# A change to a kernel

A Trainium2 kernel in raw Bass. Each change is traced through the code before it is run; then its result is given, and at the end why.

## The inputs

From the reference program:

~~~python
kernel_name = 'mk_gnn_preln_d2_gnn_r8_38e143'
~~~

The reference program's inputs, by name, type and shape:

~~~text
x: float32 [6250, 256]
src: int32 [100000]
dst: int32 [100000]
edge_attr_64: float32 [100000, 64]
edge_type_8: int32 [100000]
L0_gnn_G: float32 [256, 64]
L0_gnn_Wi: float32 [256, 256]
L0_gnn_bi: float32 [256]
L0_gnn_Wj: float32 [256, 256]
L0_gnn_bj: float32 [256]
L0_gnn_res_w1: float32 [3, 256, 256]
L0_gnn_res_b1: float32 [3, 256]
L0_gnn_res_w2: float32 [3, 256, 256]
L0_gnn_res_b2: float32 [3, 256]
L0_gnn_Wv: float32 [256, 256]
L0_gnn_bv: float32 [256]
L1_gnn_W_rel: float32 [3, 8, 256, 256]
L1_gnn_W_root: float32 [3, 256, 256]
L1_gnn_bias: float32 [3, 256]
~~~

## The kernel

This version passes the check below. Parts that the changes do not touch are left out, as marked.

~~~python
from contextlib import ExitStack
import concourse.bass as bass
from concourse import mybir
P = 128
N, E, D, RBF, REL, LAYERS, RES = 6250, 100000, 256, 64, 8, 3, 3
NT = -(-N // P)
NPAD = NT * P
TAILROWS = N - (NT - 1) * P
COLS = E // P // 4 * 4
REST = E - COLS * P
KC = COLS + 4
PIECE = 20
# ... lines 13 to 18 left out
SC, SW = 7 * P, 8 * P
# ... lines 20 to 26 left out
def wait(eng, sem, value):
    if not isinstance(value, int):
        eng.wait_ge(sem, value)
        if eng.engine in (mybir.EngineType.Activation, mybir.EngineType.DVE, mybir.EngineType.Pool):
            eng.nop(nofuse=True)
    elif value > 0:
        eng.wait_ge(sem, value)
class Sort:
# ... lines 35 to 38 left out
    def switch(self, pe, done):
        p, nc = self.p, self.p.nc
        pe.wait_ge(self.segment, done)
        for m in range(7):
            last = nc.tensor.transpose(p.wide[:, m * P:(m + 1) * P], p.Z[:, m * P:(m + 1) * P], p.ident[:, :])
# ... lines 44 to 51 left out
    def substep(self, dve, seg, i):
# ... lines 53 to 63 left out
            d = 1 << (n - 1 - i)
            if k < 7:
                a, o = (b[:, 0:SC].rearrange("p (g up h two d) -> p g up h two d", up=2, two=2, d=d, h=(1 << k) // (2 * d))
                        for b in (self.cur, out))
                self.exchange(a[:, :, 0, :, 0, :], a[:, :, 0, :, 1, :], o[:, :, 0, :, 0, :], o[:, :, 0, :, 1, :])
                last = self.exchange(a[:, :, 1, :, 0, :], a[:, :, 1, :, 1, :], o[:, :, 1, :, 1, :], o[:, :, 1, :, 0, :])
            else:
                a, o = cut(self.cur, SC, d), cut(out, SC, d)
                last = self.exchange(a[:, :, 0, :], a[:, :, 1, :], o[:, :, 0, :], o[:, :, 1, :])
        elif seg % 2 and i == 0:
            k = 8 + (seg - 1) // 2
            d = 1 << (k - 8)
            cols = SW if k > 14 else SC
            a, o, e = cut(p.wide, cols, d), cut(out, cols, d), p.E[:, 0:cols // 2].rearrange("p (g d) -> p g d", d=d)
            if k < 17:
                nc.vector.tensor_scalar(e[:, 0::2, :], a[:, 0::2, 1, :], -1.0, None, ALU.mult)
                self.stepped(dve, nc.vector.tensor_scalar(e[:, 1::2, :], a[:, 1::2, 0, :], -1.0, None, ALU.mult))
                wait(dve, self.step, self.steps)
                self.exchange(a[:, 0::2, 0, :], e[:, 0::2, :], o[:, 0::2, 0, :], o[:, 0::2, 1, :])
                last = self.exchange(a[:, 1::2, 1, :], e[:, 1::2, :], o[:, 1::2, 0, :], o[:, 1::2, 1, :])
            else:
                self.stepped(dve, nc.vector.tensor_scalar(e, a[:, :, 0, :], -1.0, None, ALU.mult))
                wait(dve, self.step, self.steps)
                last = self.exchange(a[:, :, 1, :], e, o[:, :, 0, :], o[:, :, 1, :])
        elif i == 0:
            d = P // 2
            a, o, e = cut(p.wide, SC, d), cut(out, SC, d), p.E[:, 0:SC // 2].rearrange("p (g d) -> p g d", d=d)
            self.stepped(dve, nc.vector.tensor_copy(e, a[:, :, 1, :]))
            wait(dve, self.step, self.steps)
            last = self.exchange(a[:, :, 0, :], e, o[:, :, 0, :], o[:, :, 1, :])
        else:
            d = (1 << (8 + (seg - 1) // 2 - 8 - i)) if seg % 2 else (P // 2 >> i)
            cols = SW if seg % 2 and 2 * d > P else SC
            a, o = cut(self.cur, cols, d), cut(out, cols, d)
            last = self.exchange(a[:, :, 0, :], a[:, :, 1, :], o[:, :, 0, :], o[:, :, 1, :])
        if out is p.Z:
            last.then_inc(self.segment, 1)
        else:
            self.stepped(dve, last)
        self.cur = out
    def listed(self, dve, seg):
        dve.wait_ge(self.turned, seg)
        self.stepped(dve, self.p.nc.vector.tensor_copy(self.p.E[:, 0:SC], self.p.wide[:, 0:SC]))
        wait(dve, self.step, self.steps)
class Program:
    def __init__(self, nc, ctx, a):
        self.nc, self.ctx, self.a = nc, ctx, a
        f32, i32, u8 = mybir.dt.float32, mybir.dt.int32, mybir.dt.uint8
        self.f32, self.i32, self.u8 = f32, i32, u8
        def sb(name, shape, dt=f32):
            return ctx.enter_context(nc.sbuf_tensor(name, shape, dt))
        self.xj_table = nc.dram_tensor("xj_table", [NPAD, D], f32, kind="Internal").ap()
        self.edges = nc.dram_tensor("edges", [E + P, FW], f32, kind="Internal").ap()
        self.xr = [nc.dram_tensor(f"xr{i}", [NPAD * REL, D], f32, kind="Internal").ap() for i in range(2)]
        self.X = sb("X", [P, NT * D])
        self.V = sb("V", [P, (NT + 1) * D])
        self.WT = sb("WT", [P, 9 * 512])
        self.R0 = sb("R0", [P, 2 * REL * D])
        self.GT = sb("GT", [P, D])
        self.bias9 = sb("bias9", [P, D])
        self.bcol = sb("bcol", [P, LAYERS * 2])
        self.b1, self.b1neg, self.b2 = (sb(n, [P, 2 * RES]) for n in ("b1", "b1neg", "b2"))
        self.roots = sb("roots", [P, LAYERS * 512])
        self.rows = sb("rows", [P, NCH], i32)
        self.node = sb("node", [P, NCH])
        self.flag_s, self.flag_d = sb("flag_s", [1, HALVES], i32), sb("flag_d", [1, HALVES], i32)
        self.iota = sb("iota", [P, P])
        self.ident = sb("ident", [P, P])
        self.ones = sb("ones", [P, P])
        self.lane = sb("lane", [P, 1])
        self.sign = sb("sign", [P, 1])
        self.epsc = sb("epsc", [P, 1])
        self.cnt = sb("cnt", [P, NT])
        self.padi = sb("padi", [P, NT], i32)
        self.padf = sb("padf", [P, NT])
        self.padm = sb("padm", [P, NT], u8)
        self.padkey = [sb(f"padkey{i}", [P, NT], i32) for i in range(2)]
        self.arena = sb("arena", [P, ADDR])
        self.at = 0
        K = [self.part(SW) for _ in range(4)]
# ... lines 144 to 152 stand in the diff
        assert self.at <= ADDR, self.at
        return self.arena[:, self.at - n:self.at]
    def sem(self, name):
        return self.ctx.enter_context(self.nc.semaphore(name))
    def count_step(self, dve, g, key, eq, counted):
        ALU = mybir.AluOpType
        wait(dve, counted, g - 1)
        self.nc.vector.tensor_scalar(eq[g % 2], key, self.iota[:, g:g + 1], 0.0, ALU.is_equal, ALU.add,
                                     accum_out=self.cnt[:, g:g + 1]).then_inc(counted, 1)
    def pads(self, dve, totals, ready, steps, keys):
        nc, ALU = self.nc, mybir.AluOpType
        dve.wait_ge(ready, 1)
        nc.vector.tensor_scalar(self.padi[:, :], totals, float(P - 1), None, ALU.add).then_inc(steps, 1)
        wait(dve, steps, 1)
        nc.vector.tensor_scalar(self.padi[:, :], self.padi[:, :], 7, 7, ALU.logical_shift_right,
                                ALU.logical_shift_left).then_inc(steps, 1)
        wait(dve, steps, 2)
        nc.vector.tensor_scalar(self.padf[:, :], self.padi[:, :], float(P), None, ALU.max).then_inc(steps, 1)
        wait(dve, steps, 3)
        nc.vector.scalar_tensor_tensor(self.padm[:, :], self.padf[:, :], self.lane[:, 0:1], totals, ALU.subtract,
                                       ALU.is_gt).then_inc(steps, 1)
        wait(dve, steps, 4)
        nc.vector.copy_predicated(self.K0[:, KC:KC + NT], self.padm[:, :], keys.bitcast(self.f32)).then_inc(steps, 1)
        wait(dve, steps, 5)
        nc.vector.tensor_scalar(self.K0[:, 0:SC], self.K0[:, 0:SC], self.sign[:, 0:1], None, ALU.mult).then_inc(steps, 1)
        wait(dve, steps, 6)
    def tile_flags(self, dve, flag, steps, base):
        nc, ALU = self.nc, mybir.AluOpType
        t_i, t_f, ne = self.Z[0:1, 0:NCH + 1].bitcast(self.i32), self.K0[0:1, 0:NCH + 1], self.K1[0:1, 0:NCH]
        key = self.E[0:1, 0:NCH + 1].bitcast(self.i32)
        nc.vector.tensor_scalar(t_i, key, 24, 63, ALU.logical_shift_right, ALU.bitwise_and).then_inc(steps, 1)
        wait(dve, steps, base + 1)
        nc.vector.tensor_copy(t_f, t_i).then_inc(steps, 1)
        wait(dve, steps, base + 2)
        nc.vector.tensor_tensor(ne, t_f[:, 0:NCH], t_f[:, 1:NCH + 1], ALU.not_equal).then_inc(steps, 1)
        wait(dve, steps, base + 3)
        nc.vector.scalar_tensor_tensor(ne, t_f[:, 0:NCH], 1.0, ne, ALU.add, ALU.mult).then_inc(steps, 1)
        wait(dve, steps, base + 4)
        four = ne.rearrange("p (h c) -> p h c", c=4)
        two = t_f[:, 0:NCH // 2].rearrange("p (c h) -> p c h", c=2)
        for k in range(2):
            nc.vector.scalar_tensor_tensor(two[:, k, :], four[:, :, 2 * k + 1], 64.0, four[:, :, 2 * k], ALU.mult,
                                           ALU.add).then_inc(steps, 1)
        wait(dve, steps, base + 6)
        nc.vector.scalar_tensor_tensor(flag[:, :], two[:, 1, :], 4096.0, two[:, 0, :], ALU.mult, ALU.add).then_inc(steps, 1)
        wait(dve, steps, base + 7)
    def join_stats(self, dve, stats, mean, var, tmp, sem, base):
        nc, ALU = self.nc, mybir.AluOpType
        s6 = stats.rearrange("p (t c) -> p t c", c=6)
        nc.vector.tensor_tensor(tmp, s6[:, :, 1], s6[:, :, 4], ALU.subtract).then_inc(sem, 1)
        nc.vector.tensor_tensor(mean, s6[:, :, 1], s6[:, :, 4], ALU.add).then_inc(sem, 1)
        wait(dve, sem, base + 2)
        nc.vector.scalar_tensor_tensor(tmp, tmp, D / 4.0, tmp, ALU.mult, ALU.mult).then_inc(sem, 1)
        nc.vector.tensor_scalar(mean, mean, 0.5, None, ALU.mult).then_inc(sem, 1)
        nc.vector.tensor_tensor(var, s6[:, :, 2], s6[:, :, 5], ALU.add).then_inc(sem, 1)
        wait(dve, sem, base + 5)
        nc.vector.tensor_tensor(var, var, tmp, ALU.add).then_inc(sem, 1)
        wait(dve, sem, base + 6)
        nc.vector.tensor_scalar(var, var, 1.0 / D, None, ALU.mult).then_inc(sem, 1)
        wait(dve, sem, base + 7)
    def prepare(self):
        nc, a, f32, i32 = self.nc, self.a, self.f32, self.i32
        ALU, ACT = mybir.AluOpType, mybir.ActivationFunctionType
        ds, bank = bass.ds, self.bank
        X, V, WT, R0, bias9 = self.X, self.V, self.WT, self.R0, self.bias9
        sem = self.sem
        s_pad, s_c = sem("p_pad"), sem("p_consts")
        s_x, s_ix, s_w, s_b = sem("p_x"), sem("p_indices"), sem("p_weights"), sem("p_biases")
        s_wt, s_wc = sem("p_transposed"), sem("p_wt_copied")
        s_ip, s_st, s_agg, s_ln, s_exp, s_nw = (sem("p_index_prep"), sem("p_stats"), sem("p_aggr"), sem("p_lnvar"),
                                                sem("p_rstd0"), sem("p_newton"))
        s_cnt, s_tot, s_pads, s_flag = sem("p_counted"), sem("p_totals"), sem("p_pads"), sem("p_flags")
        s_h, s_e, s_l = sem("p_h"), sem("p_exp"), sem("p_log")
        s_xs, s_tr, s_xst, s_mm, s_out = (sem("p_xs"), sem("p_xs_transposed"), sem("p_xst"), sem("p_projected"),
                                          sem("p_outputs"))
        s_ab, s_e2, s_l2 = sem("p_abs"), sem("p_exp2"), sem("p_log2")
        s_xjo = sem("p_xj_rows")
        s_wr = [sem(f"p_xj_written{i}") for i in range(3)]
        s_fl = [sem(f"p_f_loaded{i}") for i in range(2)]
        s_ts = [sem(f"p_edges_written{i}") for i in range(2)]
        s_rp, s_zr, s_sg = sem("p_repacked"), sem("p_zero_rows"), sem("p_sign")
# ... lines 234 to 236 left out
        dst = self.roots[:, 0:KC].bitcast(i32)
# ... lines 238 to 241 left out
        eq = [V[:, 5120 + k * KC:5120 + k * KC + KC // 4].bitcast(self.u8) for k in range(2)]
# ... lines 243 to 254 left out
        raw = [V[:, m * 512:(m + 1) * 512] for m in range(9)]
        rawg = V[:, 9 * 512:9 * 512 + D]
# ... lines 257 to 259 left out
        with nc.Block() as block:
            @block.gpsimd
            def _(eng):
# ... lines 263 to 273 left out
                for buf in (self.K0, self.K1, self.Z, self.E):
                    nc.gpsimd.iota(buf[:, SC:SW].bitcast(i32), pattern=[[0, P]], base=BIG, channel_multiplier=0).then_inc(s_c, 1)
# ... lines 276 to 282 left out
                nc.gpsimd.memset(self.ident[:, :], 0.0).then_inc(s_c, 1)
                nc.gpsimd.memset(self.ones[:, :], 1.0).then_inc(s_c, 1)
                nc.gpsimd.memset(self.epsc[:, :], EPS).then_inc(s_c, 1)
                nc.gpsimd.memset(V[:, NT * D:(NT + 1) * D], 0.0).then_inc(s_c, 1)
# ... lines 287 to 289 left out
                wait(eng, s_c, 20)
                nc.gpsimd.affine_select(out=self.ident[:, :], in_=self.ident[:, :], compare_op=ALU.not_equal, fill=1.0, base=0,
                                        pattern=[[-1, P]], channel_multiplier=1).then_inc(s_c, 1)
                wait(eng, s_ix, 16 * 9)
                for k in range(NPIECE + 1):
                    p = k % 2
                    wait(eng, s_fl[p], 16 * (k // 2 + 1) if k < NPIECE else 16 * (k // 2 + 2))
                    wait(eng, s_ts[p], 16 * (k // 2))
                    n = PIECE if k < NPIECE else 2
                    out = ts[p].rearrange("p (c w) -> p c w", w=FW)[:, 0:n, :]
                    nc.gpsimd.tensor_copy(out[:, :, 0:RBF], fs[p].rearrange("p (c r) -> p c r", r=RBF)[:, 0:n, :]).then_inc(s_rp, 1)
                    nc.gpsimd.tensor_copy(out[:, :, RBF].bitcast(i32), dst[:, k * PIECE:k * PIECE + n]).then_inc(s_rp, 1)
            @block.sync
            def _(sp):
# ... lines 304 to 329 left out
                for k in range(NPIECE + 1):
                    sp.wait_ge(s_rp, 2 * k + 2)
# ... lines 332 to 347 left out
            def _(act):
# ... lines 349 to 368 left out
                for m in range(9):
                    wait(act, s_wt, m + 1)
                    nc.scalar.activation(WT[:, m * 512:(m + 1) * 512], bank[m % 4][:, :], ACT.Copy).then_inc(s_wc, 1)
                wait(act, s_wt, 10)
                nc.scalar.activation(self.GT[:, :], bank[1][:, 0:D], ACT.Copy).then_inc(s_wc, 1)
# ... lines 374 to 389 left out
                def turned(t):
                    wait(act, s_tr, t + 1)
                    wait(act, s_mm, t - 1)
                    nc.scalar.activation(xst[t % 2], bank[t % 2][:, 0:D], ACT.Copy).then_inc(s_xst, 1)
# ... lines 394 to 419 left out
            def _(pe):
                pe.wait_ge(s_w, 16 * 11)
                pe.wait_ge(s_c, 21)
                for m in range(9):
                    wait(pe, s_wc, m - 3)
                    for kh in range(2):
                        for nh in range(2):
                            last = nc.tensor.transpose(bank[m % 4][:, kh * D + nh * P:kh * D + nh * P + P],
                                                       raw[m][:, nh * D + kh * P:nh * D + kh * P + P], self.ident[:, :])
                    last.then_inc(s_wt, 1)
                pe.wait_ge(s_wc, 6)
                for nh in range(2):
                    last = nc.tensor.transpose(bank[1][:, nh * P:(nh + 1) * P], rawg[:, nh * P:(nh + 1) * P], self.ident[:, :])
# ... lines 433 to 437 left out
                def front(t, p):
                    pe.wait_ge(s_xs, t + 1)
                    wait(pe, s_xst, t - 1)
                    for h in range(2):
                        last = nc.tensor.transpose(bank[p][:, h * P:(h + 1) * P], xsb[p][:, h * P:(h + 1) * P], self.ident[:, :])
                    last.then_inc(s_tr, 1)
                def back(t, p):
# ... lines 445 to 447 left out
                    for mh in range(2):
                        o = out[:, mh * P:(mh + 1) * P]
                        nc.tensor.matmul(o, bias9[:, mh * P:(mh + 1) * P], self.ident[:, 0:1].to_broadcast([P, P]),
                                         start=(mh == 0), stop=False, skip_group_check=True)
                        for k in range(2):
                            nc.tensor.matmul(o, WT[:, k * D + mh * P:k * D + mh * P + P], xst[p][:, k * P:(k + 1) * P],
                                             start=False, stop=True, skip_group_check=True)
                    o = out[:, D:2 * D]
                    nc.tensor.matmul(o, self.ident[:, 1:2].to_broadcast([P, P]), bias9[:, :], start=False, stop=False,
                                     skip_group_check=True)
                    for k in range(2):
                        last = nc.tensor.matmul(o, xst[p][:, k * P:(k + 1) * P], WT[:, 512 + k * D:512 + (k + 1) * D],
                                                start=False, stop=True, skip_group_check=True)
# ... lines 461 to 469 left out
            def _(dve):
# ... lines 471 to 474 left out
                nc.vector.tensor_copy(self.wide[:, SC:SW], self.K0[:, SC:SW]).then_inc(s_ip, 1)
# ... lines 476 to 493 left out
                nc.vector.scalar_tensor_tensor(eidc, src, float(REL), typ, ALU.mult, ALU.add).then_inc(s_ip, 1)
# ... lines 495 to 528 left out
                def back(t, p):
# ... lines 530 to 533 left out
                    nc.vector.scalar_tensor_tensor(V[:, t * D:(t + 1) * D], bank[2 + p][:, 0:D], 0.0, lb[p][:, 0:D],
# ... lines 535 to 558 left out
    def flags(self, pe, table, q):
        word = pe.value_load(table[0:1, bass.ds(q, 1)], min_val=0, max_val=(1 << 24) - 1)
        return [((word >> (6 * k)) & 63).with_bounds(min_val=0, max_val=NT) for k in range(4)]
    def interactions(self):
        nc, f32, i32 = self.nc, self.f32, self.i32
        ALU, ACT = mybir.AluOpType, mybir.ActivationFunctionType
        ds, bank, sem = bass.ds, self.bank, self.sem
        V = self.V
# ... lines 567 to 571 left out
        fT = [self.roots[:, k * 4 * P:(k + 1) * 4 * P] for k in range(2)]
        eq = [self.roots[:, 1024 + k * KC // 4:1024 + (k + 1) * KC // 4].bitcast(self.u8) for k in range(2)]
# ... lines 574 to 580 left out
        with nc.Block() as block:
            @block.gpsimd
            def _(eng):
                nc.gpsimd.iota(self.K0[:, KC:SC].bitcast(i32), pattern=[[0, SC - KC]], base=DUMMY + E,
                               channel_multiplier=1).then_inc(s_init, 1)
                def filters(g):
                    for k in range(8):
                        H, j = 2 * g + k // 4, k % 4
                        if j == 0:
                            wait(eng, s_tr, H - 8 + 1)
                            wait(eng, s_msg, 2 * (H - 8) + 2)
                        eng.indirect_dma_start(out=FR[H % 8][:, j * FW:(j + 1) * FW], out_offset=None, in_=self.edges,
                                               in_offset=bass.IndirectOffsetOnAxis(ap=self.eid[:, 4 * H + j:4 * H + j + 1], axis=0),
                                               bounds_check=E + P - 1, oob_is_err=False).then_inc(s_fr[H % 8], 16)
                def atoms(g):
                    for k in range(8):
                        H, j = 2 * g + k // 4, k % 4
                        if j == 0:
                            wait(eng, s_fr[H % 8], 64 * (H // 8 + 1))
                            wait(eng, s_msg, 2 * (H - 4) + 2)
                        eng.indirect_dma_start(out=xj[H % 4][:, j * D:(j + 1) * D], out_offset=None, in_=self.xj_table,
# ... lines 602 to 610 left out
            def _(pe):
                def seed(t):
                    nc.tensor.matmul(bank[0][:, 0:D], self.ident[:, :], V[:, ds(t * D, D)], start=True, stop=True,
                                     skip_group_check=True)
                def transposes(i, h):
# ... lines 616 to 618 left out
                    pe.nop(nofuse=True)
                    for c in range(4):
                        last = nc.tensor.transpose(bank[1 + h % 2 * 3][0:RBF, c * P:(c + 1) * P],
                                                   FR[k][:, c * FW:c * FW + RBF], self.ident[:, :])
                    last.then_inc(s_tr, 1)
                def body(i, last=False, sorting=None):
                    for h in range(8):
# ... lines 626 to 630 left out
                        for pr in range(2):
                            wait(pe, s_msg, 16 * i + 2 * h + pr - 1)
                            for j in range(2):
                                mm = nc.tensor.matmul(bank[2 + pr][:, j * D:(j + 1) * D],
                                                      fT[h % 2][0:RBF, (2 * pr + j) * P:(2 * pr + j + 1) * P],
                                                      self.GT[0:RBF, :], start=(j == 0), stop=True,
                                                      skip_group_check=True)
# ... lines 638 to 640 left out
                        for c in range(4):
# ... lines 642 to 644 left out
                            for mh in range(2):
                                mm = nc.tensor.matmul(bank[0][:, mh * P:(mh + 1) * P],
                                                      msg[pr % 4][:, c % 2 * D + mh * P:c % 2 * D + (mh + 1) * P],
                                                      hot[h % 4][:, c * P:(c + 1) * P], start=False, stop=True,
                                                      skip_group_check=True)
# ... lines 650 to 655 left out
                with pe.Fori(1, 3) as i:
# ... lines 657 to 660 left out
                with pe.Fori(4, 14) as i:
                    body(i, sorting=i - 4)
                sort.switch(pe, len(SEGS))
                with pe.Fori(14, BODIES - 1) as i:
# ... lines 665 to 667 left out
            def _(act):
                with act.Fori(0, NT) as t:
                    wait(act, s_tile, t + 1)
                    nc.scalar.activation(V[:, ds(t * D, D)], bank[0][:, 0:D], ACT.Copy).then_inc(s_taken, 1)
# ... lines 672 to 726 left out
    def finish(self):
        nc, f32, i32 = self.nc, self.f32, self.i32
        ALU, ACT = mybir.AluOpType, mybir.ActivationFunctionType
        ds, bank, sem = bass.ds, self.bank, self.sem
        X, V, WT, R0, bias9 = self.X, self.V, self.WT, self.R0, self.bias9
# ... lines 732 to 734 left out
        xts = part(1024)
        xro = [part(REL * D) for _ in range(2)]
# ... lines 737 to 746 left out
        xr2 = self.xr[0].rearrange("(n r) d -> n (r d)", r=REL)
        NBLK = -(-NT // 4)
        tiles = lambda b: min(4, NT - 4 * b) if isinstance(b, int) else 4
        with nc.Block() as block:
            @block.sync
            def _(sp):
                for k in range(2):
                    sp.dma_start(R0[:, k * REL * D:(k + 1) * REL * D].rearrange("p (r d) -> p r d", d=D),
                                 self.a["L1_gnn_W_rel"][0, :, k * P:(k + 1) * P, :].rearrange("r p d -> p r d")).then_inc(s_rel0, 16)
                for k in range(LAYERS):
                    sp.dma_start(self.roots[:, k * 512:(k + 1) * 512].rearrange("p (h d) -> p h d", h=2),
                                 self.a["L1_gnn_W_root"][k, :, :].rearrange("(h p) d -> p h d", p=P)).then_inc(s_rel0, 16)
                def write(b):
                    for j in range(tiles(b)):
# ... lines 761 to 763 left out
                        sp.dma_start(xr2[ds(t * P, P), :], xro[j % 2]).then_inc(s_wr[j % 2], 16)
                with sp.Fori(0, NBLK - 1) as b:
                    write(b)
                write(NBLK - 1)
# ... lines 768 to 770 left out
            def _(pe):
                def layer(b, m, src, done):
                    n = tiles(b) * P
                    for mh in range(2):
                        o = bank[mh][:, 0:n]
                        for k in range(2):
                            last = nc.tensor.matmul(o, WT[:, m * 512 + k * D + mh * P:m * 512 + k * D + mh * P + P], src(k),
                                                    start=(k == 0), stop=True, skip_group_check=True)
                    last.then_inc(done, 1)
                def transform(b, j):
                    t = 4 * b + j
                    pe.wait_ge(s_xt, t + 1)
                    for c in range(4):
# ... lines 784 to 787 left out
                        for k in range(2):
                            last = nc.tensor.matmul(bank[4 + c][:, :], xts[:, j * D + k * P:j * D + (k + 1) * P],
                                                    R0[:, k * REL * D + c * 512:k * REL * D + (c + 1) * 512],
                                                    start=(k == 0), stop=(k == 1))
                        last.then_inc(s_mr, 1)
                def chain(b, before):
                    nb = tiles(b)
                    vb = V[:, ds(4 * b * D, nb * D)].rearrange("p (t k n) -> p k t n", k=2, n=P)
                    for r in range(RES):
# ... lines 797 to 799 left out
                        layer(b, 2 + r, lambda k: vb[:, k, :, :], s_m1)
# ... lines 801 to 807 left out
                    for j in range(nb):
# ... lines 809 to 813 left out
                        nc.tensor.matmul(o, self.ident[:, 8:9].to_broadcast([P, P]), bias9[:, :], start=True, stop=False,
                                         skip_group_check=True)
                        for k in range(2):
                            last = nc.tensor.matmul(o, H[:, k * 512 + j * P:k * 512 + (j + 1) * P],
                                                    WT[:, 8 * 512 + k * D:8 * 512 + (k + 1) * D], start=False, stop=True,
                                                    skip_group_check=True)
                        last.then_inc(s_n, 1)
                    for j in range(nb):
# ... lines 822 to 825 left out
                        for k in range(2):
                            last = nc.tensor.transpose(bank[2 + j % 2][:, D + k * P:D + (k + 1) * P],
                                                       t1[:, j * D + k * P:j * D + (k + 1) * P], self.ident[:, :])
                        last.then_inc(s_t2, 1)
                for r in range(RES):
                    for mh in range(2):
                        for k in range(2):
                            m = (5 + r) * 512 + k * D + mh * P
                            last = nc.tensor.matmul(bank[7][:, 2 * r + mh:2 * r + mh + 1], WT[:, m:m + P],
                                                    self.b1[:, 2 * r + k:2 * r + k + 1], start=(r == mh == k == 0), stop=True,
                                                    skip_group_check=True)
# ... lines 837 to 840 left out
                with pe.Fori(2, NBLK - 1) as b:
                    chain(b, b - 1)
                chain(NBLK - 1, NBLK - 2)
                for j in range(tiles(NBLK - 1)):
                    transform(NBLK - 1, j)
            @block.scalar
            def _(act):
                nc.scalar.preload_act_table_set("natural_log_exp_and_others")
                def evac(b, j):
# ... lines 850 to 852 left out
                    for c in (0, 2):
                        wait(act, s_mr, 4 * t + c + 1)
                        nc.scalar.activation(xro[j % 2][:, c * 512:(c + 1) * 512], bank[4 + c][:, :], ACT.Copy).then_inc(s_ea, 1)
                def chain(b, before):
                    nb = tiles(b)
                    n = nb * P
                    for r in range(RES):
# ... lines 860 to 863 left out
                        for mh in range(2):
                            nc.scalar.activation(t1[:, mh * 512:mh * 512 + n], bank[mh][:, 0:n], ACT.Abs,
                                                 bias=self.b1[:, 2 * r + mh:2 * r + mh + 1]).then_inc(s_abs, 1)
# ... lines 867 to 875 left out
                    vb = V[:, ds(4 * b * D, nb * D)].rearrange("p (t k n) -> p k t n", k=2, n=P)
                    both = t1.rearrange("p (k n) -> p k n", k=2)[:, :, 0:n]
                    nc.scalar.activation(both.rearrange("p k (t n) -> p k t n", n=P), vb, ACT.Abs).then_inc(s_abs, 1)
# ... lines 879 to 891 left out
                    for j in range(nb):
                        nc.scalar.activation(t1[:, j * D:(j + 1) * D], X[:, ds((4 * b + j) * D, D)], ACT.Relu,
                                             bias=rst[:, 4 + j:5 + j], scale=rst[:, j:j + 1]).then_inc(s_h2, 1)
                    for j in range(nb):
                        t = 4 * b + j
                        wait(act, s_xt, t + 1)
                        nc.scalar.activation(V[:, ds(t * D, D)], xts[:, j * D:(j + 1) * D], ACT.Copy).then_inc(s_vt, 1)
                chain(0, None)
                chain(1, 0)
                with act.Fori(2, NBLK - 1) as b:
                    chain(b, b - 1)
                chain(NBLK - 1, NBLK - 2)
                for j in range(tiles(NBLK - 1)):
                    evac(NBLK - 1, j)
            @block.vector
            def _(dve):
# ... lines 908 to 914 left out
                def chain(b, before):
                    nb = tiles(b)
                    n = nb * P
                    vb = V[:, ds(4 * b * D, nb * D)].rearrange("p (t k n) -> p k t n", k=2, n=P)
                    for r in range(RES):
# ... lines 920 to 924 left out
                        for mh in range(2):
                            last = nc.vector.scalar_tensor_tensor(H[:, mh * 512:mh * 512 + n], bank[mh][:, 0:n],
                                                                  self.b1neg[:, 2 * r + mh:2 * r + mh + 1],
                                                                  t1[:, mh * 512:mh * 512 + n], ALU.max, ALU.add)
                        last.then_inc(s_h, 1)
                        if before is not None and r < tiles(before):
                            evac(before, r)
                        wait(dve, s_m2, RES * b + r + 1)
                        for mh in range(2):
                            last = nc.vector.scalar_tensor_tensor(vb[:, mh, :, :],
                                                                  bank[mh][:, 0:n].rearrange("p (t n) -> p t n", n=P),
                                                                  self.b2[:, 2 * r + mh:2 * r + mh + 1], vb[:, mh, :, :],
                                                                  ALU.add, ALU.add)
                        last.then_inc(s_v, 1)
                    wait(dve, s_v, RES * b + RES)
                    wait(dve, s_log, 4 * b + 4)
                    for mh in range(2):
                        last = nc.vector.scalar_tensor_tensor(H[:, mh * 512:mh * 512 + n].rearrange("p (t n) -> p t n", n=P),
                                                              vb[:, mh, :, :], 0.0,
                                                              t1[:, mh * 512:mh * 512 + n].rearrange("p (t n) -> p t n", n=P),
                                                              ALU.max, ALU.add)
                    last.then_inc(s_h, 1)
                    if before is not None:
                        evac(before, 3)
                    for j in range(nb):
                        t = 4 * b + j
                        wait(dve, s_n, t + 1)
                        xt = X[:, ds(t * D, D)]
                        nc.vector.tensor_tensor(xt, xt, bank[2 + j % 2][:, 0:D], ALU.add).then_inc(s_x, 1)
                        wait(dve, s_x, t + 1)
                        nc.vector.bn_stats(rst[:, 24 + 6 * j:30 + 6 * j], xt).then_inc(s_st, 1)
                    wait(dve, s_st, 4 * b + nb)
                    self.join_stats(dve, rst[:, 24:24 + 6 * nb], rst[:, 8:8 + nb], rst[:, 12:12 + nb], rst[:, 20:20 + nb],
                                    s_ag, 7 * b)
                    r_, q_, w_ = rst[:, 0:nb], rst[:, 4:4 + nb], rst[:, 16:16 + nb]
                    wait(dve, s_r0, b + 1)
                    nc.vector.tensor_tensor(w_, r_, r_, ALU.mult).then_inc(s_nw, 1)
                    wait(dve, s_nw, 5 * b + 1)
                    nc.vector.scalar_tensor_tensor(w_, rst[:, 12:12 + nb], EPS, w_, ALU.add, ALU.mult).then_inc(s_nw, 1)
                    wait(dve, s_nw, 5 * b + 2)
                    nc.vector.tensor_scalar(w_, w_, -0.5, 1.5, ALU.mult, ALU.add).then_inc(s_nw, 1)
                    wait(dve, s_nw, 5 * b + 3)
                    nc.vector.tensor_tensor(r_, r_, w_, ALU.mult).then_inc(s_nw, 1)
                    wait(dve, s_nw, 5 * b + 4)
                    nc.vector.scalar_tensor_tensor(q_, rst[:, 8:8 + nb], -1.0, r_, ALU.mult, ALU.mult).then_inc(s_nw, 1)
                    if before is not None:
                        wait(dve, s_mr, 16 * before + 16)
                        wait(dve, s_vt, 4 * b)
                    for j in range(nb):
                        t = 4 * b + j
                        wait(dve, s_t2, t + 1)
                        nc.vector.tensor_copy(xts[:, j * D:(j + 1) * D], bank[2 + j % 2][:, D:2 * D]).then_inc(s_xt, 1)
                nc.vector.tensor_scalar(self.b1neg[:, :], self.b1[:, :], -1.0, None, ALU.mult).then_inc(s_c1, 1)
                wait(dve, s_c0, 1)
                nc.vector.tensor_tensor(self.b2[:, :], self.b2[:, :], bank[7][:, 0:2 * RES], ALU.add).then_inc(s_c1, 1)
                wait(dve, s_c1, 2)
                chain(0, None)
                chain(1, 0)
                with dve.Fori(2, NBLK - 1) as b:
                    chain(b, b - 1)
                chain(NBLK - 1, NBLK - 2)
                for j in range(tiles(NBLK - 1)):
                    evac(NBLK - 1, j)
    def relational_layer(self, l):
        nc, a, f32, i32 = self.nc, self.a, self.f32, self.i32
        ALU, ACT = mybir.AluOpType, mybir.ActivationFunctionType
        ds, bank, sem = bass.ds, self.bank, self.sem
        X, V = self.X, self.V
        last_layer = l == LAYERS - 1
        self.at = 0
        ring = [self.part(4 * D) for _ in range(8)]
        hot = [self.WT[:, k * 4 * P:(k + 1) * 4 * P] for k in range(8)]
        xro = [self.part(REL * D) for _ in range(2)]
        xts = self.part(D)
        roots = [self.roots[:, 512 * k:512 * (k + 1)] for k in range(LAYERS)]
        rel = self.R0[:, :]
        table = self.xr[l % 2]
        nxt = self.xr[(l + 1) % 2].rearrange("(n r) d -> n (r d)", r=REL)
        nm = f"r{l}_"
        s_in = self.s_in
        def arrived(body):
# ... lines 1006 to 1011 stand in the diff
            s_w, s_ea = sem(nm + "weights"), sem(nm + "rel_out")
            s_wr = [sem(f"{nm}written{i}") for i in range(2)]
        with nc.Block() as block:
            @block.sync
            def _(sp):
                if not last_layer:
                    for k in range(2):
                        sp.dma_start(rel[:, k * REL * D:(k + 1) * REL * D].rearrange("p (r d) -> p r d", d=D),
                                     a["L1_gnn_W_rel"][l + 1, :, k * P:(k + 1) * P, :].rearrange("r p d -> p r d")).then_inc(s_w, 16)
                    def write(t, p):
                        sp.wait_ge(s_ea, 4 * t + 15)
                        sp.dma_start(nxt[ds(t * P, P), :], xro[p]).then_inc(s_wr[p], 16)
                    with sp.Fori(0, NT // 2) as i:
                        write(2 * i, 0)
                        write(2 * i + 1, 1)
                    write(NT - 1, 0)
                    sp.wait_ge(s_wr[0], 16 * (NT - NT // 2))
                    sp.wait_ge(s_wr[1], 16 * (NT // 2))
                    sp.wait_ge(s_w, 32)
                else:
                    G = 7
                    with sp.Fori(0, NT // G - 1) as i:
                        sp.wait_ge(s_res, i + 1)
                        sp.dma_start(a["out"][ds(i * G * P, G * P), :].rearrange("(t p) d -> p t d", p=P),
                                     X[:, ds(i * G * D, G * D)].rearrange("p (t d) -> p t d", d=D)).then_inc(s_out, 16)
                    sp.wait_ge(s_res, NT // G)
                    sp.dma_start(a["out"][(NT - G) * P:(NT - 1) * P, :].rearrange("(t p) d -> p t d", p=P),
                                 X[:, (NT - G) * D:(NT - 1) * D].rearrange("p (t d) -> p t d", d=D)).then_inc(s_out, 16)
                    sp.dma_start(a["out"][(NT - 1) * P:N, :], X[0:TAILROWS, (NT - 1) * D:NT * D]).then_inc(s_out, 16)
                    sp.wait_ge(s_out, 16 * (NT // G + 1))
            @block.gpsimd
            def _(eng):
                for c in range(NCH):
                    H, j = divmod(c, 4)
                    if j == 0:
                        wait(eng, s_agg, 4 * (H - 8) + 4)
                    eng.indirect_dma_start(out=ring[H % 8][:, j * D:(j + 1) * D], out_offset=None, in_=table,
                                           in_offset=bass.IndirectOffsetOnAxis(ap=self.rows[:, c:c + 1], axis=0),
                                           bounds_check=N * REL - 1, oob_is_err=False).then_inc(s_in[H % 8], 16)
# ... lines 1051 to 1056 stand in the diff
                                            self.node[:, 4 * H:4 * H + 4].unsqueeze(2).to_broadcast([P, 4, P]),
                                            ALU.is_equal).then_inc(s_hot, 1)
                if last_layer:
                    G = 7
                    wait(dve, s_kept, NT + 2)
                    with dve.Fori(0, NT // G) as i:
                        xg = X[:, ds(i * G * D, G * D)]
                        nc.vector.tensor_tensor(xg, xg, V[:, ds(i * G * D, G * D)], ALU.add).then_inc(s_res, 1)
            @block.scalar
            def _(act):
                def take(t):
                    wait(act, s_tile, t + 1)
                    for mh in range(2):
                        last = nc.scalar.activation(V[:, ds(t * D + mh * P, P)], bank[0][:, mh * P:(mh + 1) * P], ACT.Relu,
                                                    bias=self.bcol[:, 2 * l + mh:2 * l + mh + 1])
                    last.then_inc(s_taken, 1)
                def out(t, p):
                    if last_layer:
                        wait(act, s_mr, t + 1)
                        wait(act, s_xt, t + 2)
                        nc.scalar.activation(V[:, ds(t * D, D)], bank[1][:, 0:D], ACT.Copy).then_inc(s_kept, 1)
                        return
                    for c in range(4):
                        wait(act, s_mr, 4 * t + c + 1)
                        if c == 0:
                            if not isinstance(t, int):
                                wait(act, s_wr[p], 8 * (t - p))
                            elif t >= 2:
                                wait(act, s_wr[p], 16 * (t // 2))
                        nc.scalar.activation(xro[p][:, c * 512:(c + 1) * 512], bank[4 + c][:, :], ACT.Copy).then_inc(s_ea, 1)
                def hand(t):
                    wait(act, s_taken, t + 1)
                    nc.scalar.activation(xts, V[:, ds(t * D, D)], ACT.Copy).then_inc(s_xt, 1)
                def tile(t, p):
# ... lines 1091 to 1096 stand in the diff
                hand(0)
                tile(1, 1)
                tile(2, 0)
                tile(3, 1)
                with act.Fori(2, NT // 2) as i:
                    tile(2 * i, 0)
                    tile(2 * i + 1, 1)
                tile(NT - 1, 0)
                out(NT - 1, 0)
# ... lines 1106 to 1116 stand in the diff
                        pe.wait_ge(s_kept, t2)
                        for k in range(2):
# ... lines 1119 to 1131 stand in the diff
                with pe.Fori(0, BODIES) as i:
                    for h in range(8):
                        fl = self.flags(pe, self.flag_d, BODY // 4 * i + h)
                        pe.wait_ge(s_hot, 8 * i + h + 1)
                        pe.wait_ge(s_in[h], arrived(i + 1))
                        for c in range(4):
                            for mh in range(2):
                                mm = nc.tensor.matmul(bank[0][:, mh * P:(mh + 1) * P],
                                                      ring[h][:, c * D + mh * P:c * D + (mh + 1) * P],
                                                      hot[h][:, c * P:(c + 1) * P], start=False, stop=True,
                                                      skip_group_check=True)
                            mm.then_inc(s_agg, 1)
                            self.tile_end(pe, fl[c], BODY * i + 4 * h + c, s_agg, s_tile, s_taken, seed, use)
                use(NT + 1)
    def skewed(self, eng, front, back):
        front(0, 0)
        front(1, 1)
        back(0, 0)
        front(2, 0)
        back(1, 1)
        with eng.Fori(1, NT // 2) as i:
            front(2 * i + 1, 1)
            back(2 * i, 0)
            front(2 * i + 2, 0)
            back(2 * i + 1, 1)
        back(NT - 1, 0)
def build(nc, a):
    with ExitStack() as ctx:
        p = Program(nc, ctx, a)
        p.prepare()
        p.interactions()
        p.finish()
        for l in range(LAYERS):
            p.relational_layer(l)
_INS = ["x", "src", "dst", "edge_attr_64", "edge_type_8", "L0_gnn_G", "L0_gnn_Wi", "L0_gnn_bi", "L0_gnn_Wj",
        "L0_gnn_bj", "L0_gnn_res_w1", "L0_gnn_res_b1", "L0_gnn_res_w2", "L0_gnn_res_b2", "L0_gnn_Wv", "L0_gnn_bv",
        "L1_gnn_W_rel", "L1_gnn_W_root", "L1_gnn_bias"]
def kernel(**inputs):
    import numpy as _np
    import concourse.bacc as _bacc
    from concourse import mybir as _mybir
    from concourse.bass_utils import run_bass_kernel_spmd as _run
    nc = _bacc.Bacc("TRN2", target_bir_lowering=False, num_devices=1)
    arrays, args = {}, {}
    for name in _INS:
        x = _np.ascontiguousarray(inputs[name])
        arrays[f"in_{name}_dram"] = x
        args[name] = nc.dram_tensor(f"in_{name}_dram", x.shape, _mybir.dt.from_np(x.dtype), kind="ExternalInput").ap()
    args["out"] = nc.dram_tensor("out_0_dram", (N, D), _mybir.dt.float32, kind="ExternalOutput").ap()
    build(nc, args)
    r = _run(nc, [arrays], core_ids=[0])
    return r.results[0]["out_0_dram"]
~~~

## The check

Each version is built for the chip and then run in the instruction-level simulator with its race detector on. The run must end, and the outputs must be finite and agree with the reference within bounds. A version can fail by a data race, a semaphore race, a deadlock, NaN or inf, wrong values, a read of memory that it has not written, or a refusal by the build. The simulator fills memory that was never written with NaN and refuses most reads of bytes that still belong to an earlier tile. The race detector takes semaphore waits and drains, with what follows from them, as order. Queue order serves between TensorE's matmuls and transposes, except in the row-tile case below; on another engine it does not order a compute instruction's write after an earlier compute instruction's read, whatever the distance. It also counts as data races, when nothing orders them, two engines on one PSUM bank and 32-partition quadrant, reads included; two matmuls from different row tiles of one tiling mode into one bank and quadrant; and two Pool instructions in which different Q7 cores both read or both write the same 16 partitions, the cores being counted from each operand's start partition. A wait on an engine's compute instruction covers its earlier compute instructions. Most reads of SBUF or PSUM bytes last written under another tensor's name are refused, padding included.

## Change 1, to the kernel above

~~~diff
--- before.py
+++ after.py
@@ -144,9 +144,10 @@
         self.K0, self.K1, self.Z, self.E = K
         self.dkey = self.part(KC).bitcast(i32)
         self.shared = self.at
-        self.wide = ctx.enter_context(nc.psum_tensor("wide", [P, SW], f32))
-        self.bank = [ctx.enter_context(nc.psum_tensor(f"bank{i}", [P, 512], f32)) for i in range(6)]
-        self.bank += [self.wide[:, k * 512:(k + 1) * 512] for k in range(2)]
+        self.bank = [ctx.enter_context(nc.psum_tensor(f"bank{i}", [P, 512], f32)) for i in range(4)]
+        self.upper = ctx.enter_context(nc.psum_tensor("upper", [P, 2048], f32))
+        self.bank += [self.upper[:, k * 512:(k + 1) * 512] for k in range(4)]
+        self.wide = self.upper[:, 1024:2048]
         self.s_in = [self.sem(f"gathered{k}") for k in range(8)]
     def part(self, n):
         self.at += n
@@ -1006,6 +1007,16 @@
             return 64 * (body + BODIES * l)
         s_hot, s_agg, s_tile, s_taken = sem(nm + "hot"), sem(nm + "agg"), sem(nm + "tile"), sem(nm + "taken")
         s_xt, s_mr = sem(nm + "xt"), sem(nm + "rel")
+        s_rp, s_re = sem(nm + "root_products"), [sem(nm + "roots_kept" + k) for k in ("_dve", "_act")]
+        NBLK = -(-NT // 4)
+        def block_of(b):
+            n = min(4, NT - 4 * b)
+            return n * P, V[:, 4 * b * D:(4 * b + n) * D].rearrange("p (t k n) -> p k t n", k=2, n=P)
+        def keep(eng, copy, mh):
+            for b in range(NBLK):
+                n, vb = block_of(b)
+                wait(eng, s_rp, b + 1)
+                copy(vb[:, mh, :, :], bank[1 + b % 2 * 3 + mh][:, 0:n].rearrange("p (t n) -> p t n", n=P)).then_inc(s_re[mh], 1)
         if last_layer:
             s_kept, s_res, s_out = sem(nm + "kept"), sem(nm + "residual"), sem(nm + "out")
         else:
@@ -1051,6 +1062,7 @@
             @block.vector
             def _(dve):
                 iota = self.iota[:, :].unsqueeze(1).to_broadcast([P, 4, P])
+                keep(dve, nc.vector.tensor_copy, 0)
                 for H in range(HALVES):
                     wait(dve, s_agg, 4 * (H - 8) + 4)
                     nc.vector.tensor_tensor(hot[H % 8].rearrange("p (c n) -> p c n", n=P), iota,
@@ -1091,6 +1103,7 @@
                     take(t)
                     out(t - 1, 1 - p)
                     hand(t)
+                keep(act, lambda out, in_: nc.scalar.activation(out, in_, ACT.Copy), 1)
                 act.sem_inc(s_xt, 1)
                 act.sem_inc(s_kept if last_layer else s_ea, 2 if last_layer else 11)
                 take(0)
@@ -1106,11 +1119,20 @@
             @block.tensor
             def _(pe):
                 def seed(t):
+                    nc.tensor.matmul(bank[0][:, 0:D], self.ident[:, :], V[:, ds(t * D, D)], start=True, stop=True,
+                                     skip_group_check=True)
+                def root_products():
+                    for b in range(NBLK):
+                        n, vb = block_of(b)
+                        for mh in range(2):
+                            wait(pe, s_re[mh], b - 1)
+                            for k in range(2):
+                                last = nc.tensor.matmul(bank[1 + b % 2 * 3 + mh][:, 0:n],
+                                                        roots[l][:, k * D + mh * P:k * D + mh * P + P], vb[:, k, :, :],
+                                                        start=(k == 0), stop=(k == 1))
+                        last.then_inc(s_rp, 1)
                     for mh in range(2):
-                        for k in range(2):
-                            nc.tensor.matmul(bank[0][:, mh * P:(mh + 1) * P], roots[l][:, k * D + mh * P:k * D + mh * P + P],
-                                             V[:, ds(t * D + k * P, P)], start=(mh == 0 and k == 0), stop=True,
-                                             skip_group_check=True)
+                        pe.wait_ge(s_re[mh], NBLK)
                 def use(t2):
                     pe.wait_ge(s_xt, t2)
                     if last_layer:
@@ -1119,13 +1141,14 @@
                             last = nc.tensor.transpose(bank[1][:, k * P:(k + 1) * P], xts[:, k * P:(k + 1) * P], self.ident[:, :])
                         last.then_inc(s_mr, 1)
                         return
-                    for c in range(4):
+                    pe.nop(nofuse=True)
+                    with pe.Fori(0, 4) as c:
                         pe.wait_ge(s_ea, 4 * t2 + c)
                         for k in range(2):
-                            last = nc.tensor.matmul(bank[4 + c][:, :], xts[:, k * P:(k + 1) * P],
-                                                    rel[:, k * REL * D + c * 512:k * REL * D + (c + 1) * 512],
-                                                    start=(k == 0), stop=(k == 1))
+                            last = nc.tensor.matmul(self.upper[:, ds(c * 512, 512)], xts[:, k * P:(k + 1) * P],
+                                                    rel[:, ds(k * REL * D + c * 512, 512)], start=(k == 0), stop=(k == 1))
                         last.then_inc(s_mr, 1)
+                root_products()
                 if not last_layer:
                     pe.wait_ge(s_w, 32)
                 seed(0)
~~~

### Trace

1. The diff, hunk by hunk.
- PSUM: `bank` 0 to 3 stay single tensors; a new `upper` [P, 2048] gives banks 4 to 7; `wide` becomes columns 1024:2048 of `upper`.
- New semaphores `s_rp`, `s_re[0]`, `s_re[1]` per layer, with helpers `block_of` and `keep`.
- DVE runs `keep(..., 0)` before the hot loop.
- ACT runs `keep(..., 1)` before its `sem_inc` lines.
- PE: `seed` becomes one identity matmul from V into bank 0; `root_products` uses banks 1, 2, 4, 5 and rewrites V through `keep`.
- `use`: the four-way Python loop becomes `pe.Fori(0, 4)` with register offsets into `upper` and `rel`, after a `nop`.

2. PSUM space and names. Before: `wide` 2 banks plus 6. Now: 4 plus `upper` at 2048 × 4 = 8192 bytes, 4 banks. The total is 8 banks, 16 KiB, exactly the size of PSUM. Bank 6 is `upper[:, 1024:1536]` and bank 7 is `upper[:, 1536:2048]`, which are `wide` halves 0 and 1, so the old aliasing is kept. `wide` is now an access pattern instead of a tensor. The printed uses, such as `p.wide[:, m * P:(m + 1) * P]`, `self.wide[:, SC:SW]` and `cut(p.wide, ...)`, slice it or send it where K0-type patterns also go (`cut(self.cur, ...)`). SW = 1024, so the top slice ends at column 2048 of `upper`. The body of `cut` is left out. All bytes of banks 4 to 7 now carry one name, so no read meets a foreign name.

3. Does `root_products` compute the former seeds? Formerly `bank[0][:, mh*P..]` = sum over k of `roots[l][k*D+mh*P].T @ V[t*D+k*P..]`. Now the moving operand is `vb[:, k, :, :]`, [P, 4, 128], where element (k, t, n) sits at V column (4b+t)*256 + k*128 + n. The stationary slice is identical. `keep` writes `vb[:, mh, :, :]`, column (4b+t)*256 + mh*128 + n. `seed(t)` then computes ident.T @ V[:, t*D:(t+1)*D], giving columns mh*128+n as before. The numbers agree apart from fp32 rounding.

4. Shapes. NT = 49, so NBLK = 13. Blocks 0 to 11 have n = 512; block 12 has one tile, n = 128, V columns 12288:12544. Output `bank[..][:, 0:n]` is at most 2 KiB, one bank. The copy splits it into [P, t, 128], matching the destination. `finish` uses the same form of moving operand in `layer`. PSUM read by DVE and ACT into fp32 SBUF is legal.

5. Is V overwritten while its products still need it? `keep` at b waits `s_rp` >= b+1, and the increment sits on the last of the block's four matmuls (mh = 1, k = 1). TensorE matmuls complete in program order, so both mh products have read both k halves. DVE writes half 0 and ACT half 1, which are disjoint. The in-place update holds.

6. Bank reuse. b = 0: banks 1, 2, no wait. b = 1: banks 4, 5, wait value 0. b = 2: banks 1, 2 after `s_re[mh]` >= 1, which is the copy of block 0. b = 7: banks 4, 5 after >= 6, the copy of block 5. b = 12: banks 1, 2 after >= 11, the copy of block 10. Each wait names the exact earlier reader. While PE fills one pair, DVE reads bank 1 or 4 and ACT bank 2 or 5. Could DVE and ACT be on one bank? `1 + b % 2 * 3 + mh` gives {1, 4} against {2, 5}, never shared.

7. Progress. PE produces block 0 and 1 without waits; DVE and ACT need `s_rp` 1, 2; PE block 2 needs `s_re` 1. Neither consumer waits on anything else first: the DVE hot loop and the ACT `sem_inc` lines come after `keep`, and PE reaches `s_w`, `s_hot` and `s_in` only after `root_products`. SP's weight loads and the Pool gathers' first eight rounds need nothing from these. There is no cycle.

8. V afterwards. The seeds read V written by DVE and ACT; PE has passed `pe.wait_ge(s_re[mh], NBLK)` for both. `take(t)` on ACT then writes V[t*D..], half 0 of which DVE wrote. It waits `s_tile` >= t+1, raised by PE after the `s_re` waits, so DVE's write is ordered through PE. The last seed may name tile NT = 49, columns 12544:12800, inside V's (NT+1)*D. `block_of` never touches those, and the `memset` of `V[:, NT * D:(NT + 1) * D]` wrote them. The interaction `seed` has the same operands.

9. Accumulation into bank 0. The seed has `start=True` over 256 columns, so it clears the bank's bits and sets those of columns 0 to 255. The later `start=False` aggregation then adds. Before, start fell only on the first of four matmuls; one wide matmul sets the same bits. The root products use one start per bank with k = 1 adding, and each pair closes before the bank is reused.

10. `use` with the hardware loop. For product t, t2 = t+2. `s_ea` begins with 11. t = 0: waits 8, 9, 10, 11, all met. t = 1: c = 0 waits 12, ACT's first evacuation. t = 48 (t2 = 50): 200 to 203; after tile 47 `s_ea` reaches 11 + 192 = 203. Values match the unrolled form. `s_mr` still rises once per c, four per call, so `out` waits at 4t+c+1 are unchanged.

11. Addresses there: output `c * 512` covers 0 to 1536, plus 512 gives 2048, each piece exactly one bank. `rel` offset for k = 1, c = 3 is 2048 + 1536, ending at 4096, the width of R0. Could a loop branch let a matmul pass before `s_xt`? `pe.nop(nofuse=True)` carries the wait ahead of the loop, and the sequencer does not proceed until it is met. Inside the loop each register wait stands directly before its first matmul. The last call, `use(NT + 1)`, makes an integer plus a loop value; the builder is trusted with that sum. A register-held PSUM output start on TensorE is new in the printed code; the Trainium skill's PSUM page limits an output to one bank, which holds here, and states no ban.

12. First `use` after the roots: banks 4 and 5 (or bank 1 in the last layer) were read by DVE and ACT in `keep`. Those reads are covered by the `s_re` >= 13 waits. Successive writes while ACT evacuates are at different banks, guarded by `4 * t2 + c`.

13. Delayed `sem_inc` lines on ACT: PE needs `s_xt` and `s_ea` only in `use`, after the roots. The amounts are unchanged. Each new semaphore has one incrementing engine and rising waits. Nine more are allocated; the full count cannot be formed from the printed lines, but those visible stay below the 256 on the core, of which some are reserved.

14. Weighing. No fault follows from the printed lines. Remaining risk lies in the builder's acceptance of the dynamic PSUM destination in a nested loop, and in unseen uses of `wide`. The riskiest new access is the in-place rewrite of V by two engines, closed by `last.then_inc(s_rp, 1)` and `pe.wait_ge(s_re[mh], NBLK)`. The forecast is that the version will pass.

Verdict before the run: it passes the check (chance of passing: 80 in 100).

### Result

The version passed the check. It also gave the right result on a Trainium2 chip.

## Why change 1 passed

A near version failed with a semaphore race:

~~~text
SemaphoreRace: DVE (I-22648) increments semaphore 213:r0_roots_kept from 2 to 3 and is not ordered after PE (I-23295)'s wait for it >= 2, which can be met by Activation (I-23082) (incremented it to 2) and also by this update: on hardware the wait may pass after either.
~~~

From that version to this one:

~~~diff
--- before.py
+++ after.py
@@ -1008,5 +1008,5 @@
         s_hot, s_agg, s_tile, s_taken = sem(nm + "hot"), sem(nm + "agg"), sem(nm + "tile"), sem(nm + "taken")
         s_xt, s_mr = sem(nm + "xt"), sem(nm + "rel")
-        s_rp, s_re = sem(nm + "root_products"), sem(nm + "roots_kept")
+        s_rp, s_re = sem(nm + "root_products"), [sem(nm + "roots_kept" + k) for k in ("_dve", "_act")]
         NBLK = -(-NT // 4)
         def block_of(b):
@@ -1017,5 +1017,5 @@
                 n, vb = block_of(b)
                 wait(eng, s_rp, b + 1)
-                copy(vb[:, mh, :, :], bank[1 + b % 2 * 3 + mh][:, 0:n].rearrange("p (t n) -> p t n", n=P)).then_inc(s_re, 1)
+                copy(vb[:, mh, :, :], bank[1 + b % 2 * 3 + mh][:, 0:n].rearrange("p (t n) -> p t n", n=P)).then_inc(s_re[mh], 1)
         if last_layer:
             s_kept, s_res, s_out = sem(nm + "kept"), sem(nm + "residual"), sem(nm + "out")
@@ -1125,6 +1125,6 @@
                     for b in range(NBLK):
                         n, vb = block_of(b)
-                        wait(pe, s_re, 2 * b - 2)
                         for mh in range(2):
+                            wait(pe, s_re[mh], b - 1)
                             for k in range(2):
                                 last = nc.tensor.matmul(bank[1 + b % 2 * 3 + mh][:, 0:n],
@@ -1132,5 +1132,6 @@
                                                         start=(k == 0), stop=(k == 1))
                         last.then_inc(s_rp, 1)
-                    pe.wait_ge(s_re, 2 * NBLK)
+                    for mh in range(2):
+                        pe.wait_ge(s_re[mh], NBLK)
                 def use(t2):
                     pe.wait_ge(s_xt, t2)
~~~

The delicate place is bank reuse in `root_products`. Two engines drain each pair of banks: DVE reads bank 1 or 4 and ACT reads bank 2 or 5. PE may refill bank `1 + b % 2 * 3 + mh` only after that engine's copy of block b-2.

`wait(pe, s_re[mh], b - 1)` keeps this right. Each semaphore has one incrementing engine, so a count of b-1 means its copies of blocks 0 to b-2 are done. At b = 2 it is `s_re[0]` >= 1 before bank 1 and `s_re[1]` >= 1 before bank 2.

The near version had both engines raise one `s_re`, and PE waited for `2 * b - 2`. At b = 2 that is the `it >= 2` of the message. Both blocks' products are already released, because PE does not wait at b = 0 and 1. DVE's copies of blocks 0 and 1 alone could give 2 while ACT still reads block 0 from bank 2. The message names this pattern: Activation raised the count to 2, and DVE's update from 2 to 3 is not ordered after PE's wait.

The deciding rule comes from the message: a wait must not be one that can also be met by an increment ordered neither after the wait nor after the increments it counted. The passing code meets it with one semaphore per engine. The in-place write into V rests on `last.then_inc(s_rp, 1)`, placed after all four matmuls of a block.

The trace in hindsight. The forecast was right. Steps 5 and 6 decided it, with step 13's remark that each new semaphore has one incrementing engine. Recounted: NBLK = 13; the wait at b = 7 is 6 and at b = 12 is 11; `s_ea` reaches 11 + 192 = 203. Step 11 guessed at the builder, both for the `nop` before the loop and for the sum in `use(NT + 1)`. Step 2 rested on the left-out body of `cut`, and step 13 could not form the semaphore total. The pass settles that the build accepts the register-held PSUM output, the `wide` slices and the nine added semaphores. The separate chip result shows that this version also computes correctly there.

To carry over. When a change makes two engines drain buffers that a third refills, check that each refill waits on a count only its own reader raises, or one whose uncounted increments are ordered after the wait or after the increments it counted; otherwise a summed count can be met by one reader running a block ahead.
